# A change to a kernel

A Trainium2 kernel in Tile for eight cores. Each change is traced through the code before it is run; then its result is given, and at the end why.

## The inputs

From the reference program:

~~~python
kernel_name = 'mk_xattn_ffn_d1_seqx_r4_b780c4'
~~~

The reference program's inputs, by name, type and shape, before any split over the cores:

~~~text
x: bfloat16 [1, 2048, 256]
ctx_1024: bfloat16 [1, 1601, 256]
L0_xattn_Wq: bfloat16 [256, 256]
L0_xattn_bq: bfloat16 [256]
L0_xattn_Wk: bfloat16 [256, 256]
L0_xattn_bk: bfloat16 [256]
L0_xattn_Wv: bfloat16 [256, 256]
L0_xattn_bv: bfloat16 [256]
L0_xattn_Wo: bfloat16 [256, 256]
L0_xattn_bo: bfloat16 [256]
L0_ffn_w1: bfloat16 [1024, 256]
L0_ffn_b1: bfloat16 [1024]
L0_ffn_w2: bfloat16 [256, 1024]
L0_ffn_b2: bfloat16 [256]
~~~

## The kernel

This version passes the check below.

~~~python
import concourse.bass as bass
from concourse import mybir
from concourse.kernels.custom_comms.operand import get_peer_info
from concourse.libnrt import PhysicalAddress, logical_to_physical_core_id
from concourse.masks import make_identity
A = mybir.ActivationFunctionType
O = mybir.AluOpType
X = mybir.AxisListType.X
f32 = mybir.dt.float32
bf = mybir.dt.bfloat16
i32 = mybir.dt.int32
f16 = mybir.dt.float16
PSUM = bass.MemoryType.PSUM
S = 1601
NB = 13
NCH = 32
LAST = S - 12 * 128
MAGIC = 1536.0
BIG = 2.0**80
EPS = 1e-5
FLOOR1 = 256e-5 * EPS
FLOOR2 = 1e-5 * EPS**0.5
GROUPS = [list(range(8))]
def input_shard_spec():
    ax = ("core_a", "core_b", "hbm")
    return {
        "x": (None, ax, None),
        "L0_ffn_w1": (ax, None),
        "L0_ffn_w2": (None, ax),
    }
def kernel(tc, ins, outs):
    nc = tc.nc
    x, ctx = ins["x"], ins["ctx_1024"]
    wq, wk, wv, wo = (ins["L0_xattn_W" + c] for c in "qkvo")
    bq, bv, bo = (ins["L0_xattn_b" + c] for c in "qvo")
    w1, b1, w2, b2 = (ins["L0_ffn_" + n] for n in ("w1", "b1", "w2", "b2"))
    out = outs[0]
    with tc.sbuf_pool(name="sb", bufs=1) as p:
        def T(shape, dt, name):
            return p.tile(shape, dt, name=name)
        xs = T([128, 2, 256], bf, "xs")
        nc.sync.dma_start(out=xs[:], in_=x[0].rearrange("(p t) d -> p t d", t=2))
        brow = T([1, 3, 256], bf, "brow")
        wq_s = T([128, 2, 256], bf, "wq_s")
        wk_s = T([128, 2, 256], bf, "wk_s")
        nc.sync.dma_start(out=wq_s[:], in_=wq[:, :].rearrange("(k p) d -> p k d", p=128))
        nc.sync.dma_start(out=wk_s[:], in_=wk[:, :].rearrange("(k p) d -> p k d", p=128))
        cx = T([128, NB, 256], bf, "cx")
        for c in range(3):
            nc.sync.dma_start(
                out=cx[:, 4 * c : 4 * c + 4, :],
                in_=ctx[0, 512 * c : 512 * c + 512, :].rearrange("(j p) d -> p j d", p=128),
            )
            if c == 0:
                nc.sync.dma_start(out=brow[:, 0, :], in_=bq[None, :])
        nc.sync.dma_start(out=cx[:LAST, 12, :], in_=ctx[0, 1536:S, :])
        w1s = T([128, 256], bf, "w1s")
        w2s = T([128, 2, 128], bf, "w2s")
        nc.sync.dma_start(out=w1s[:], in_=w1[:, :])
        nc.sync.dma_start(out=w2s[:], in_=w2[:, :].rearrange("(k p) f -> p k f", p=128))
        wo_s = T([128, 2, 256], bf, "wo_s")
        wv_s = T([128, 2, 256], bf, "wv_s")
        nc.sync.dma_start(out=wo_s[:], in_=wo[:, :].rearrange("(k p) d -> p k d", p=128))
        nc.sync.dma_start(out=wv_s[:], in_=wv[:, :].rearrange("(k p) d -> p k d", p=128))
        nc.sync.dma_start(out=brow[:, 1, :], in_=bv[None, :])
        nc.sync.dma_start(out=brow[:, 2, :], in_=bo[None, :])
        b1r = T([128, 1024], bf, "b1r")
        nc.sync.dma_start(out=b1r[:], in_=b1[None, :].to_broadcast([128, 1024]))
        b2b = T([128, 256], bf, "b2b")
        G = nc.gpsimd
        idb = T([128, 128], bf, "idb")
        make_identity(nc, idb[:])
        warm = T([128, 512], bf, "warm")
        nc.vector.addr_align(256, offset=206, max_nops=0)
        nc.vector.memset(warm[:], 0.0)
        tiny = T([128, 1], f32, "tiny")
        nc.scalar.activation(out=tiny[:], in_=warm[:, 0:1], func=A.Exp)
        mhalf = T([128, 2], f32, "mhalf")
        nc.vector.memset(mhalf[:], -0.5)
        magic = T([128, 1], f32, "magic")
        nc.vector.memset(magic[:], MAGIC)
        phalf = T([128, 1], f32, "phalf")
        nc.vector.memset(phalf[:], 0.5)
        mone = T([128, 1], f32, "mone")
        nc.vector.memset(mone[:], -1.0)
        nmagic = T([128, 1], f32, "nmagic")
        nc.vector.memset(nmagic[:], -MAGIC)
        onesb = T([128, 128], bf, "onesb")
        nc.vector.memset(onesb[:], 1.0)
        onesf = T([128, 128], f32, "onesf")
        nc.vector.memset(onesf[:], 1.0)
        idh = T([128, 128], f16, "idh")
        nbig = T([128, 128], bf, "nbig")
        ctxT = [T([128, 2, 512 if c < 3 else LAST], bf, f"ctxT{c}") for c in range(4)]
        xnT = [T([128, 2, 128], bf, f"xnT{t}") for t in range(2)]
        wqk = T([128, 2, 256], bf, "wqk")
        qb = T([128, 2], f32, "qb")
        qT = [T([128, 2, 128], bf, f"qT{t}") for t in range(2)]
        part = T([128, 2], f32, "part")
        junk = T([128, 256], f32, "junk")
        tot = T([128, 2], f32, "tot")
        totg = T([128, 8, 2], f32, "totg")
        wraw = T([128, 512], bf, "wraw")
        bcol = T([128, 4], bf, "bcol")
        woT = T([128, 2, 256], bf, "woT")
        wvo = T([128, 2, 256], bf, "wvo")
        bsum = T([128, 256], f32, "bsum")
        slot = T([128, 512], bf, "slot")
        every = T([128, 8, 512], bf, "every")
        xn = [T([128, 256], bf, f"xn{t}") for t in range(2)]
        rs = [T([128, 1], f32, f"rs{t}") for t in range(2)]
        mv = [T([128, 2], f32, f"mv{t}") for t in range(2)]
        P = [[T([128, 512 if c < 3 else LAST], bf, f"P{t}{c}") for c in range(4)] for t in range(2)]
        E = [T([128, 512 if c < 3 else LAST], f32, f"E{c}") for c in range(4)]
        MK = [T([128, 512 if c < 3 else LAST], bf, f"MK{c}") for c in range(4)]
        M8 = [T([128, 32], f32, f"M8{t}") for t in range(2)]
        NM = [T([128, 1], f32, f"NM{t}") for t in range(2)]
        FL = T([128, NCH], bf, "FL")
        FI = T([1, 4], i32, "FI")
        FX = T([128, 2], bf, "FX")
        cand = [T([128, NCH, 8], f32, f"cand{t}") for t in range(2)]
        cand2 = T([128, NCH * 8], f32, "cand2")
        rsum = [T([128, 4], f32, f"rsum{t}") for t in range(2)]
        res = [T([128, 7, 256], bf, f"res{t}") for t in range(2)]
        wk1 = T([128, S], f32, "wk1")
        wk2 = T([128, S], f32, "wk2")
        wkp = T([128, S], bf, "wkp")
        cnt = T([128, 1], f32, "cnt")
        pp_cm = tc.psum_pool(name="ps", bufs=1)
        pp = pp_cm.__enter__()
        def B(tag, shape, dt):
            return pp.tile(shape, dt, name="p" + tag, tag=tag, bufs=1)
        ENG = {mybir.EngineType.PE, mybir.EngineType.Activation, mybir.EngineType.DVE, mybir.EngineType.Pool}
        with tc.manual_schedule(engines=ENG):
            pwarm = B("x", [128, 512], f32)
            def dummy(n):
                for i in range(n):
                    nc.tensor.matmul(pwarm[:], warm[:, 0:128], warm[:], start=True, stop=True)
            def lnstat(t):
                st = T([128, 6], f32, f"st{t}")
                nc.vector.bn_stats(out=st[:], in_=xs[:, t, :])
                nc.vector.bn_aggr(out=mv[t][:], in_=st[:])
                nc.vector.tensor_scalar(out=rs[t][:], in0=mv[t][:, 1:2], scalar1=EPS, scalar2=None, op0=O.add)
                G.tensor_tensor(out=rs[t][:], in0=rs[t][:], in1=mhalf[:, 0:1], op=O.pow)
            pcs = {}
            def ctx_t(c, half=None):
                if half is None:
                    pc = B(("a2", "x", "b1", "x")[c], [128, 2, 512], bf)
                    js, off = range(4 if c < 3 else 1), 0
                else:
                    pc = B(("a2", "a1")[half], [128, 2, 256], bf)
                    js, off = range(2 * half, 2 * half + 2), 256 * half
                for j in js:
                    rows = 128 if c < 3 else LAST
                    for k in range(2):
                        nc.tensor.transpose(
                            pc[:, k, j * 128 - off : j * 128 - off + rows],
                            cx[:rows, 4 * c + j, k * 128 : (k + 1) * 128],
                            idb[:rows, :rows],
                        )
                pcs[c, half] = pc
            def ctx_e(c, eng, half=None):
                w = 512 if c < 3 else LAST
                pc = pcs[c, half]
                d = slice(0, w) if half is None else slice(256 * half, 256 * half + 256)
                src = pc[:, :, :w] if half is None else pc[:]
                if eng == "v":
                    nc.vector.tensor_copy(out=ctxT[c][:, :, d], in_=src)
                else:
                    nc.scalar.activation(out=ctxT[c][:, :, d], in_=src, func=A.Copy)
            def xn_(t):
                nc.vector.tensor_scalar(
                    out=xn[t][:], in0=xs[:, t, :], scalar1=mv[t][:, 0:1], scalar2=rs[t][:],
                    op0=O.subtract, op1=O.mult,
                )
            pxt, pqs = {}, {}
            def xn_t(t):
                pxt[t] = B("b2", [128, 2, 128], bf)
                for k in range(2):
                    nc.tensor.transpose(pxt[t][:, k, :], xn[t][:, k * 128 : (k + 1) * 128], idb[:])
            def proj(t):
                for j in range(2):
                    pq = pqs[t, j] = B(("b0", "r" if t == 0 else "x")[j], [128, 128], f32)
                    for k in range(2):
                        nc.tensor.matmul(
                            pq[:], wqk[:, k, j * 128 : (j + 1) * 128], xnT[t][:, k, :], start=k == 0, stop=k == 1
                        )
            def qt(t, engs):
                for j in range(2):
                    if engs[j] == "v":
                        nc.vector.tensor_scalar(
                            out=qT[t][:, j, :], in0=pqs[t, j][:], scalar1=1.0 / 16, scalar2=qb[:, j : j + 1],
                            op0=O.mult, op1=O.add,
                        )
                    else:
                        nc.scalar.activation(
                            out=qT[t][:, j, :], in_=pqs[t, j][:], func=A.Identity, scale=1.0 / 16,
                            bias=qb[:, j : j + 1],
                        )
            SC = [[None] * 4, [None] * 4]
            def score(t, c):
                w = 512 if c < 3 else LAST
                if c < 3:
                    tl = B("ab"[t] + str(c), [128, 512], f32)
                    SC[t][c] = tl[:, :]
                else:
                    SC[t][c] = R[:, 65 * t : 65 * t + 65]
                parts = [slice(0, 256), slice(256, 512)] if (t, c) == (0, 0) else [slice(0, w)]
                for i, d in enumerate(parts):
                    for k in range(2):
                        nc.tensor.matmul(
                            SC[t][c][:, d], qT[t][:, k, :], ctxT[c][:, k, d], start=k == 0 and i == 0, stop=k == 1,
                            skip_group_check=True,
                        )
            def scan_steps(t, c):
                n = 10 if c < 3 else 2
                w = 512 if c < 3 else LAST
                for i in range(n):
                    lo, hi = w * i // n, w * (i + 1) // n
                    nc.vector.max(out=cand[t][:, 10 * c + i, :], in_=SC[t][c][:, lo:hi])
                    yield
            def scan(t, c):
                for _ in scan_steps(t, c):
                    pass
            def top32(t):
                m8 = M8[t]
                src = cand[t][:].rearrange("p a b -> p (a b)")
                nc.vector.max(out=m8[:, 0:8], in_=src)
                yield
                for r in range(3):
                    nc.vector.match_replace(
                        out=cand2[:], in_to_replace=m8[:, 8 * r : 8 * r + 8], in_values=src, imm_value=-3.0e38
                    )
                    yield
                    src = cand2[:]
                    nc.vector.max(out=m8[:, 8 * r + 8 : 8 * r + 16], in_=src)
                    if r < 2:
                        yield
            def hidden(t):
                nc.vector.tensor_scalar(
                    out=FL[:], in0=cand[t][:, :, 7], scalar1=M8[t][:, 31:32], scalar2=None, op0=O.is_gt, op1=O.add,
                    accum_out=FX[:, t : t + 1],
                )
            dummy(4)
            dummy(2)
            lnstat(0)
            lnstat(1)
            G.tensor_scalar(out=nbig[:], in0=idb[:], scalar1=-BIG, scalar2=None, op0=O.mult)
            G.dma_start(out=b2b[:], in_=b2[None, :].to_broadcast([128, 256]))
            pw = B("r", [128, 2, 256], f32)
            for i in range(2):
                for o in range(2):
                    nc.tensor.matmul(
                        pw[:, i, :], wq_s[:, o, i * 128 : (i + 1) * 128], wk_s[:, o, :], start=o == 0, stop=o == 1
                    )
            nc.scalar.activation(out=wqk[:], in_=pw[:], func=A.Copy)
            xn_(0)
            pm = B("b1", [128, 512], f32)
            for i in range(2):
                nc.tensor.matmul(
                    pm[:, i : i + 1], brow[:, 0, i * 128 : (i + 1) * 128], onesb[0:1, 0:1], start=True, stop=True
                )
            nc.vector.tensor_copy(out=bcol[:, 0:2], in_=pm[:, 0:2])
            xn_t(0)
            nc.vector.tensor_copy(out=xnT[0][:], in_=pxt[0][:])
            for j in range(2):
                for o in range(2):
                    nc.tensor.matmul(
                        pm[:, 4 + j : 5 + j], wk_s[:, o, j * 128 : (j + 1) * 128], bcol[:, o : o + 1],
                        start=o == 0, stop=o == 1,
                    )
            nc.vector.tensor_scalar(out=qb[:], in0=pm[:, 4:6], scalar1=1.0 / 16, scalar2=None, op0=O.mult)
            ctx_t(0, 0)
            ctx_e(0, "v", 0)
            proj(0)
            ctx_t(0, 1)
            qt(0, "sv")
            ctx_e(0, "v", 1)
            xn_(1)
            ctx_t(1)
            ctx_e(1, "s")
            score(0, 0)
            ctx_t(2)
            xn_t(1)
            ctx_e(2, "s")
            scan(0, 0)
            score(0, 1)
            ctx_t(3)
            score(0, 2)
            nc.scalar.activation(out=xnT[1][:], in_=pxt[1][:], func=A.Copy)
            ctx_e(3, "s")
            proj(1)
            qt(1, "ss")
            R = B("r", [128, 512], f32)
            score(1, 3)
            score(0, 3)
            pt = B("x", [128, 512], bf)
            for k in range(2):
                nc.tensor.transpose(pt[:, k * 128 : k * 128 + 128], w1s[:, k * 128 : (k + 1) * 128], idb[:])
                nc.tensor.transpose(pt[:, 256 + k * 128 : 384 + k * 128], w2s[:, k, :], idb[:])
            nc.scalar.activation(out=junk[:], in_=w1s[:], func=A.Abs, accum_out=part[:, 0:1])
            nc.scalar.activation(out=junk[:], in_=w2s[:], func=A.Abs, accum_out=part[:, 1:2])
            nc.scalar.activation(out=wraw[:], in_=pt[:], func=A.Copy)
            scan(0, 1)
            scan(0, 2)
            scan(0, 3)
            scan_b = [scan_steps(1, c) for c in range(4)]
            next(scan_b[3])
            g_0 = top32(0)
            next(g_0)
            score(1, 0)
            pm = B("b2", [128, 512], f32)
            nc.tensor.matmul(pm[:, 0:2], onesf[:], part[:], start=True, stop=True)
            for i in range(2):
                nc.tensor.matmul(
                    pm[:, 2 + i : 3 + i], brow[:, 1, i * 128 : (i + 1) * 128], onesb[0:1, 0:1], start=True, stop=True
                )
            nc.scalar.activation(out=tot[:], in_=pm[:, 0:2], func=A.Copy)
            nc.scalar.activation(out=bcol[:, 2:4], in_=pm[:, 2:4], func=A.Copy)
            pt = B("x", [128, 2, 256], bf)
            for k in range(2):
                for c in range(2):
                    nc.tensor.transpose(
                        pt[:, k, c * 128 : c * 128 + 128], wo_s[:, c, k * 128 : (k + 1) * 128], idb[:]
                    )
            nc.scalar.activation(out=woT[:], in_=pt[:], func=A.Copy)
            nc.scalar.activation(out=NM[0][:], in_=M8[0][:, 0:1], func=A.Copy, scale=-1.0)
            score(1, 1)
            score(1, 2)
            pv = B("x", [128, 2, 256], f32)
            for k in range(2):
                for o in range(2):
                    nc.tensor.matmul(
                        pv[:, k, :], wv_s[:, o, k * 128 : (k + 1) * 128], woT[:, o, :], start=o == 0, stop=o == 1
                    )
            nc.scalar.activation(out=wvo[:], in_=pv[:], func=A.Copy)
            pb_ = R[:, 256:512]
            for o in range(2):
                nc.tensor.matmul(
                    pb_, bcol[:, 2 + o : 3 + o].to_broadcast([128, 128]), woT[:, o, :], start=False, stop=False,
                    skip_group_check=True,
                )
            nc.tensor.matmul(pb_, onesb[0:1, :], brow[:, 2, :], start=False, stop=True, skip_group_check=True)
            nc.scalar.activation(out=bsum[:], in_=pb_, func=A.Copy)
            def maskexp(t, cs):
                for c in cs:
                    nc.scalar.activation(out=MK[c][:], in_=SC[t][c], func=A.Relu, scale=-1.0, bias=M8[t][:, 31:32])
                    nc.tensor.matmul(SC[t][c], nbig[:], MK[c][:], start=False, stop=True, skip_group_check=True)
            def expsum(t, c):
                nc.scalar.activation(
                    out=P[t][c][:], in_=SC[t][c], func=A.Exp, bias=NM[t][:], accum_out=rsum[t][:, c : c + 1]
                )
            def keep_warm(n, bank="x"):
                pd = B(bank, [128, 512], f32)
                for i in range(n):
                    nc.tensor.matmul(pd[:], warm[:, 0:128], warm[:], start=True, stop=True)
            def one_scan():
                for g_ in scan_b:
                    try:
                        next(g_)
                        return True
                    except StopIteration:
                        pass
                return False
            def run(*gs):
                gs = list(gs)
                while gs:
                    for g_ in list(gs):
                        try:
                            next(g_)
                        except StopIteration:
                            gs.remove(g_)
            one_scan()
            for _ in g_0:
                one_scan()
            maskexp(0, range(4))
            while one_scan():
                pass
            Z = [[T([128, 1], f32, f"z{t}_{i}") for i in range(32)] for t in range(2)]
            def fill():
                hidden(0)
                yield
                nc.vector.tensor_copy(out=idh[:], in_=idb[:])
                yield
                nc.vector.tensor_reduce(out=Z[0][26][:], in_=rsum[0][:], axis=X, op=O.add)
                yield
                nc.vector.reciprocal(out=Z[0][27][:], in_=Z[0][26][:])
            def expe(c):
                nc.scalar.activation(out=E[c][:], in_=SC[1][c], func=A.Exp, bias=NM[1][:])
            g_t = top32(1)
            next(g_t)
            for c in range(4):
                expsum(0, c)
            nc.scalar.activation(out=NM[1][:], in_=M8[1][:, 0:1], func=A.Copy, scale=-1.0)
            run(g_t, fill())
            keep_warm(2)
            with tc.collective(replica_groups=GROUPS, shared_outs=[totg[:]], sems=1) as cc:
                inc = cc.remote_dma_broadcast_einops(totg[:], tot[:], remote_sem=cc.sems[0], repeat="R p f -> S p R f")
                cc.wait_inc(cc.sems[0], inc, acquire=[totg[:]])
            ws = T([128, 2], f32, "ws")
            ws4 = T([128, 4, 2], f32, "ws4")
            G.tensor_tensor(out=ws4[:], in0=totg[:, 0:4, :], in1=totg[:, 4:8, :], op=O.add)
            G.tensor_tensor(out=ws4[:, 0:2, :], in0=ws4[:, 0:2, :], in1=ws4[:, 2:4, :], op=O.add)
            G.tensor_tensor(out=ws[:], in0=ws4[:, 0, :], in1=ws4[:, 1, :], op=O.add)
            G.tensor_scalar(out=ws[:], in0=ws[:], scalar1=1.0 / 262144, scalar2=1e-5, op0=O.mult, op1=O.max)
            wsk = T([128, 1], f32, "wsk")
            G.tensor_scalar(out=wsk[:], in0=ws[:, 0:1], scalar1=1.0 / 256, scalar2=None, op0=O.mult)
            winv = T([128, 1], f32, "winv")
            idw = T([128, 128], f32, "idw")
            G.tensor_tensor(out=winv[:], in0=wsk[:], in1=mone[:], op=O.pow)
            hi = T([128, 2], f32, "hi")
            lo = T([128, 2], f32, "lo")
            G.tensor_scalar(out=hi[:], in0=ws[:], scalar1=0.5, scalar2=None, op0=O.mult)
            G.tensor_scalar(out=lo[:], in0=ws[:], scalar1=-0.5, scalar2=None, op0=O.mult)
            tn = T([128, 512], bf, "tn")
            xb = T([128, 2, 256], f32, "xb")
            for i in range(2):
                d = slice(256 * i, 256 * i + 256)
                G.tensor_scalar(out=slot[:, d], in0=wraw[:, d], scalar1=hi[:, i : i + 1], scalar2=None, op0=O.is_gt)
                G.tensor_scalar(out=tn[:, d], in0=wraw[:, d], scalar1=lo[:, i : i + 1], scalar2=None, op0=O.is_lt)
            G.tensor_tensor(out=slot[:, 0:512], in0=slot[:, 0:512], in1=tn[:], op=O.subtract)
            with tc.collective(replica_groups=GROUPS, shared_outs=[every[:]], sems=1) as cc:
                inc = cc.remote_dma_broadcast_einops(every[:], slot[:], remote_sem=cc.sems[0], repeat="R p f -> S p R f")
                G.tensor_scalar(out=idw[:], in0=idb[:], scalar1=winv[:], scalar2=None, op0=O.mult)
                for t in range(2):
                    G.tensor_tensor(out=xb[:, t, :], in0=xs[:, t, :], in1=bsum[:], op=O.add)
                cc.wait_inc(cc.sems[0], inc, acquire=[every[:]])
            w1T = every[:, :, 0:256].rearrange("p r (k f) -> p k r f", k=2)
            w2T = every[:, :, 256:512]
            ys = [T([128, 256], bf, f"y{t}") for t in range(2)]
            TG = [("a0", "a1", "a2", "x"), ("b0", "b1", "b2", "r")]
            PT = [T([128, NB, 128], bf, f"PT{t}") for t in range(2)]
            D = [{} for _ in range(2)]
            sqj = T([128, 256], bf, "sqj")
            x1s = [T([128, 256], f32, f"x1{t}") for t in range(2)]
            x1bs = [T([128, 256], f32, f"x1b{t}") for t in range(2)]
            cens = [T([128, 256], f32, f"cen{t}") for t in range(2)]
            q1s = [T([128, 256], f16, f"q1{t}") for t in range(2)]
            q1Ts = [T([128, 2, 128], bf, f"q1T{t}") for t in range(2)]
            dgs = [T([128, 128], bf, f"dg{t}") for t in range(2)]
            ges = [T([128, 1025], f32, f"ge{t}") for t in range(2)]
            sqs = [T([128, 512], bf, f"sq{h}") for h in range(2)]
            q2s = [T([128, 1024], f16, f"q2{t}") for t in range(2)]
            q2Ts = [T([128, 8, 128], bf, f"q2T{t}") for t in range(2)]
            V = nc.vector
            def pt_t(t, c):
                if c < 3:
                    D[t]["pb", c] = B(TG[t][c], [128, 5, 128], bf)
                pb = D[t]["pb", min(c, 2)]
                if c < 3:
                    for j in range(4):
                        nc.tensor.transpose(pb[:, j, :], P[t][c][:, j * 128 : j * 128 + 128], idb[:])
                else:
                    pb = D[t]["pb", 3] = pb[:, 4, :] if t == 0 else B("a2", [128, 128], bf)
                    nc.tensor.transpose(pb[:LAST, :], P[t][3][:], idb[:])
            def pt_e(t, c, eng):
                pb = D[t]["pb", c]
                prs = [(PT[t][:, 4 * c : 4 * c + 4, :], pb[:, 0:4, :])]
                if c == 2:
                    prs.append((PT[t][:LAST, 12, :], D[t]["pb", 3][:LAST, :]))
                for o_, i_ in prs:
                    if eng == "v":
                        V.tensor_copy(out=o_, in_=i_)
                    else:
                        nc.scalar.activation(out=o_, in_=i_, func=A.Copy)
            uTs = [T([128, 2, 128], bf, f"uT{t}") for t in range(2)]
            def attn(t, c, pu=None, js=None):
                js = js or range(4 * c, 4 * c + 4 if c < 2 else NB)
                if pu is None and js[0] == 0:
                    D[t]["pu"] = B(TG[t][0], [128, 2, 128], f32)
                pu = D[t]["pu"] if pu is None else pu
                for j in js:
                    rows = 128 if j < 12 else LAST
                    for dk in range(2):
                        nc.tensor.matmul(
                            pu[:, dk, :], cx[:rows, j, dk * 128 : (dk + 1) * 128], PT[t][:rows, j, :],
                            start=j == 0 and dk == 0, stop=j == NB - 1 and dk == 1, skip_group_check=True,
                        )
            def ut(t, eng):
                if eng == "v":
                    V.tensor_copy(out=uTs[t][:], in_=D[t]["pu"][:])
                else:
                    nc.scalar.activation(out=uTs[t][:], in_=D[t]["pu"][:], func=A.Copy)
            vx = [T([128, 2, 256], bf, f"vx{i}") for i in range(2)]
            pvx = {}
            def vals(h):
                pb = pvx[h] = B(("x", "a2")[h], [128, 2, 256], f32)
                for i in range(2):
                    n = 256 * h + 128 * i
                    for k in range(2):
                        nc.tensor.matmul(
                            pb[:, i, :], ctxT[2][:, k, n : n + 128], wvo[:, k, :], start=k == 0, stop=k == 1
                        )
            def vals_e(h):
                nc.scalar.activation(out=vx[h][:], in_=pvx[h][:], func=A.Copy)
            def attn_v():
                D[1]["pa"] = B(TG[1][1], [128, 512], f32)
                for j in (10, 11, 8, 9):
                    nc.tensor.matmul(
                        D[1]["pa"][:, 0:256], PT[1][:, j, :], vx[j // 2 - 4][:, j % 2, :], start=j == 10, stop=False
                    )
            def proj_o(t, first=True):
                if first:
                    D[t]["pa"] = B(TG[t][1], [128, 512], f32)
                for k in range(2):
                    nc.tensor.matmul(
                        D[t]["pa"][:, 0:256], uTs[t][:, k, :], wvo[:, k, :], start=k == 0 and first, stop=k == 1
                    )
            def s_rinv(t):
                V.tensor_reduce(out=Z[t][26][:], in_=rsum[t][:], axis=X, op=O.add)
                V.reciprocal(out=Z[t][27][:], in_=Z[t][26][:])
            def s_x1(t):
                V.scalar_tensor_tensor(
                    out=x1s[t][:], in0=D[t]["pa"][:, 0:256], scalar=Z[t][27][:], in1=xb[:, t, :], op0=O.mult, op1=O.add,
                    accum_out=Z[t][6][:],
                )
            def s_cen(t):
                V.tensor_scalar(
                    out=cens[t][:], in0=x1s[t][:], scalar1=256.0, scalar2=Z[t][6][:], op0=O.mult, op1=O.subtract
                )
            def s_cmax(t):
                V.tensor_reduce(out=Z[t][8][:], in_=cens[t][:], axis=X, op=O.max, apply_absolute_value=True)
            def s_var(t):
                nc.scalar.activation(
                    out=sqj[:], in_=cens[t][:], func=A.Square, scale=1.0 / 4096, accum_out=Z[t][7][:]
                )
            def s_sd(t):
                z = Z[t]
                G.tensor_scalar(
                    out=z[9][:], in0=z[7][:], scalar1=1.0 + EPS, scalar2=EPS**2, op0=O.mult, op1=O.add
                )
                G.tensor_tensor(out=z[10][:], in0=z[9][:], in1=phalf[:], op=O.pow)
            def s_a1(t):
                z = Z[t]
                V.reciprocal(out=z[15][:], in_=z[10][:])
                G.tensor_scalar(
                    out=dgs[t][:], in0=idw[:], scalar1=z[12][:], scalar2=z[10][:], op0=O.mult, op1=O.mult
                )
                G.tensor_scalar(
                    out=z[13][:], in0=z[11][:], scalar1=z[15][:], scalar2=wsk[:], op0=O.mult, op1=O.mult
                )
            def s_q1(t):
                z = Z[t]
                V.tensor_scalar(
                    out=z[11][:], in0=z[8][:], scalar1=FLOOR1, scalar2=1.0 / 127, op0=O.max, op1=O.mult
                )
                V.reciprocal(out=z[12][:], in_=z[11][:])
                V.tensor_scalar(out=q1s[t][:], in0=cens[t][:], scalar1=z[12][:], scalar2=MAGIC, op0=O.mult, op1=O.add)
            def s_x1b(t):
                G.tensor_tensor(out=x1bs[t][:], in0=x1s[t][:], in1=b2b[:], op=O.add)
            def s_q1p(t):
                pb = D[t]["p1"] = B(TG[t][1], [128, 2, 128], f16)
                for k in range(2):
                    nc.tensor.transpose(pb[:, k, :], q1s[t][:, k * 128 : (k + 1) * 128], idh[:])
            def s_q1t(t, eng):
                pb = D[t]["p1"]
                if eng == "v":
                    V.tensor_scalar(out=q1Ts[t][:], in0=pb[:], scalar1=-MAGIC, scalar2=None, op0=O.add)
                else:
                    nc.scalar.activation(out=q1Ts[t][:], in_=pb[:], func=A.Identity, bias=nmagic[:])
            def ffn1(t, h):
                ph = D[t]["ph", h] = B(TG[t][2 + h], [128, 512], f32)
                for k in range(2):
                    nc.tensor.matmul(
                        ph[:], q1Ts[t][:, k, :], w1T[:, k, 4 * h : 4 * h + 4, :], start=k == 0, stop=False
                    )
            def ffn1b(t, h):
                nc.tensor.matmul(
                    D[t]["ph", h][:], dgs[t][:], b1r[:, 512 * h : 512 * h + 512], start=False, stop=True
                )
            def gelu(t, h):
                d = slice(512 * h, 512 * h + 512)
                nc.scalar.activation(out=ges[t][:, d], in_=D[t]["ph", h][:], func=A.Gelu, scale=Z[t][13][:])
            def gsq(t, h, eng="s"):
                d = slice(512 * h, 512 * h + 512)
                if eng == "s":
                    nc.scalar.activation(
                        out=sqs[h][:], in_=ges[t][:, d], func=A.Square, scale=1.0 / 32, accum_out=Z[t][18 + h][:]
                    )
                else:
                    V.scalar_tensor_tensor(
                        out=sqs[h][:], in0=ges[t][:, d], scalar=1.0 / 1024, in1=ges[t][:, d], op0=O.mult, op1=O.mult,
                        accum_out=Z[t][18 + h][:],
                    )
            def gmax(t, h):
                V.tensor_reduce(
                    out=(Z[t][17][:], ges[t][:, 1024:1025])[h == 0], in_=ges[t][:, 512 * h : 512 + 513 * h],
                    axis=X, op=O.max, apply_absolute_value=True,
                )
            def s_q2(t):
                z = Z[t]
                V.tensor_scalar(
                    out=z[22][:], in0=z[17][:], scalar1=FLOOR2, scalar2=1.0 / 127, op0=O.max, op1=O.mult
                )
                yield
                V.reciprocal(out=z[25][:], in_=z[22][:])
            def s_ms(t):
                z = Z[t]
                V.tensor_scalar(out=z[20][:], in0=z[18][:], scalar1=EPS, scalar2=z[19][:], op0=O.add, op1=O.add)
                yield
                G.tensor_tensor(out=z[21][:], in0=z[20][:], in1=mhalf[:, 0:1], op=O.pow)
            def s_q2b(t, cols):
                z = Z[t]
                n = 0
                for eng, w in cols:
                    if eng in "vg":
                        (V if eng == "v" else G).tensor_scalar(
                            out=q2s[t][:, n : n + w], in0=ges[t][:, n : n + w], scalar1=z[25][:], scalar2=MAGIC,
                            op0=O.mult, op1=O.add,
                        )
                    else:
                        nc.scalar.activation(
                            out=q2s[t][:, n : n + w], in_=ges[t][:, n : n + w], func=A.Identity, scale=z[25][:],
                            bias=magic[:],
                        )
                    n += w
            def s_a2(t):
                z = Z[t]
                V.tensor_scalar(
                    out=z[30][:], in0=z[21][:], scalar1=z[22][:], scalar2=ws[:, 1:2], op0=O.mult, op1=O.mult
                )
            def s_q2p(t, h):
                pb = D[t]["p2", h] = B(TG[t][h], [128, 4, 128], f16)
                for r in range(4):
                    nc.tensor.transpose(pb[:, r, :], q2s[t][:, 512 * h + 128 * r : 512 * h + 128 * r + 128], idh[:])
            def s_q2t(t, h, lo, hi, eng):
                src = D[t]["p2", h][:, lo - 4 * h : hi - 4 * h, :]
                if eng == "v":
                    V.tensor_scalar(out=q2Ts[t][:, lo:hi, :], in0=src, scalar1=-MAGIC, scalar2=None, op0=O.add)
                else:
                    nc.scalar.activation(out=q2Ts[t][:, lo:hi, :], in_=src, func=A.Identity, bias=nmagic[:])
            def ffn2(t, lo, hi):
                if lo == 0:
                    D[t]["pf"] = B(TG[t][2], [128, 512], f32)
                for r in range(lo, hi):
                    nc.tensor.matmul(
                        D[t]["pf"][:, 0:256], q2Ts[t][:, r, :], w2T[:, r, :], start=r == 0, stop=r == 7
                    )
            def s_y(t):
                V.scalar_tensor_tensor(
                    out=ys[t][:], in0=D[t]["pf"][:, 0:256], scalar=Z[t][30][:], in1=x1bs[t][:], op0=O.mult, op1=O.add
                )
            def stt(c):
                V.scalar_tensor_tensor(
                    out=P[1][c][:], in0=SC[1][c], scalar=M8[1][:, 31:32], in1=E[c][:],
                    op0=O.is_ge, op1=O.mult, accum_out=rsum[1][:, c : c + 1],
                )
            def recount(t):
                for c in range(4):
                    w = 512 if c < 3 else LAST
                    sc = B(("a0", "a2", "b2", "r")[c], [128, 512], f32)[:, :w]
                    for k in range(2):
                        nc.tensor.matmul(sc, qT[t][:, k, :], ctxT[c][:, k, :], start=k == 0, stop=k == 1)
                    nc.scalar.activation(out=wk1[:, 512 * c : 512 * c + w], in_=sc, func=A.Copy)
                V.tensor_scalar(
                    out=wkp[:], in0=wk1[:], scalar1=M8[t][:, 31:32], scalar2=-32.0, op0=O.is_ge, op1=O.add,
                    accum_out=cnt[:],
                )
                pc = B("x", [128, 512], f32)
                nc.tensor.matmul(pc[0:1, 0:1], onesf[:, 0:1], cnt[:], start=True, stop=True)
                nc.scalar.activation(out=FI[:, 3:4], in_=pc[0:1, 0:1], func=A.Copy)
            def redo(t):
                src = wk1
                V.max(out=M8[t][:, 0:8], in_=src[:])
                for r in range(3):
                    V.match_replace(
                        out=wk2[:], in_to_replace=M8[t][:, 8 * r : 8 * r + 8], in_values=src[:], imm_value=-3.0e38
                    )
                    src = wk2
                    V.max(out=M8[t][:, 8 * r + 8 : 8 * r + 16], in_=src[:])
                nc.scalar.activation(out=NM[t][:], in_=M8[t][:, 0:1], func=A.Copy, scale=-1.0)
                nc.scalar.activation(out=wk2[:], in_=wk1[:], func=A.Exp, bias=NM[t][:])
                V.scalar_tensor_tensor(
                    out=wkp[:], in0=wk1[:], scalar=M8[t][:, 31:32], in1=wk2[:], op0=O.is_ge, op1=O.mult,
                    accum_out=Z[t][26][:],
                )
                V.reciprocal(out=Z[t][27][:], in_=Z[t][26][:])
                for lo, hi in ((0, 8), (8, 13)):
                    pb = B("x", [128, 8, 128], bf)
                    for j in range(lo, hi):
                        rows = 128 if j < 12 else LAST
                        nc.tensor.transpose(pb[:rows, j - lo, :], wkp[:, 128 * j : 128 * j + rows], idb[:])
                    n = min(hi, 12) - lo
                    nc.scalar.activation(out=PT[t][:, lo : lo + n, :], in_=pb[:, 0:n, :], func=A.Copy)
                nc.scalar.activation(out=PT[t][:LAST, 12, :], in_=pb[:LAST, 4, :], func=A.Copy)
                pu = D[t]["pu"] if t else B("a0", [128, 2, 128], f32)
                for c in range(3):
                    attn(t, c, pu)
                nc.scalar.activation(out=uTs[t][:], in_=pu[:], func=A.Copy)
                for k in range(2):
                    nc.tensor.matmul(
                        D[t]["pa"][:, 0:256], uTs[t][:, k, :], wvo[:, k, :], start=k == 0, stop=k == 1
                    )
                if t == 0:
                    s_x1(0)
                    s_cen(0)
                    s_cmax(0)
                    s_var(0)
            E_ = mybir.EngineType
            def flags(i):
                return nc.values_load(
                    FI[0:1, i : i + 1], engines=[E_.PE, E_.Activation, E_.DVE, E_.Pool], min_val=0, max_val=1 << 18,
                    skip_runtime_bounds_check_because="only compared with zero",
                )
            for c in range(4):
                pt_t(0, c)
            pt_e(0, 0, "s")
            pt_e(0, 1, "s")
            expe(0)
            stt(0)
            pt_e(0, 2, "s")
            expe(1)
            hidden(1)
            stt(1)
            expe(2)
            stt(2)
            attn(0, 0)
            attn(0, 1)
            vals(0)
            attn(0, 2)
            pt_t(1, 0)
            pf_ = B("a1", [128, 512], f32)
            nc.tensor.matmul(pf_[0:1, 0:2], onesb[:, 0:1], FX[:], start=True, stop=True)
            for t in range(2):
                nc.tensor.matmul(pf_[0:1, 2:3], onesb[:, 0:1], FX[:, t : t + 1], start=t == 0, stop=t == 1)
            nc.scalar.activation(out=FI[:, 0:3], in_=pf_[0:1, 0:3], func=A.Copy)
            pt_e(1, 0, "s")
            ut(0, "s")
            expe(3)
            vals(1)
            vals_e(1)
            pt_t(1, 1)
            pt_e(1, 1, "v")
            attn(1, 0, js=range(0, 2))
            proj_o(0)
            stt(3)
            pt_t(1, 2)
            attn(1, 0, js=range(2, 4))
            pt_t(1, 3)
            pt_e(1, 2, "s")
            vals_e(0)
            s_x1(0)
            V.tensor_reduce(out=Z[1][26][:], in_=rsum[1][:], axis=X, op=O.add)
            V.reciprocal(out=Z[1][27][:], in_=Z[1][26][:])
            s_cen(0)
            attn(1, 1)
            attn(1, 2, js=(12,))
            rv = flags(2)
            ut(1, "s")
            attn_v()
            proj_o(1, False)
            s_cmax(0)
            s_var(0)
            with tc.If(rv > 0):
                for t in range(2):
                    rt = flags(t)
                    with tc.If(rt > 0):
                        recount(t)
                        ru = flags(3)
                        with tc.If(ru > 0):
                            redo(t)
            nc.scalar.activation(out=tiny[:], in_=E[3][:, 0:1], func=A.Gelu)
            s_q1(0)
            s_sd(0)
            s_x1(1)
            s_q1p(0)
            s_q1t(0, "v")
            s_a1(0)
            s_cen(1)
            s_cmax(1)
            s_var(1)
            keep_warm(2, "b0")
            ffn1(0, 0)
            ffn1b(0, 0)
            gelu(0, 0)
            ffn1(0, 1)
            s_q1(1)
            s_sd(1)
            s_a1(1)
            ffn1b(0, 1)
            s_q1p(1)
            s_q1t(1, "v")
            gelu(0, 1)
            gmax(0, 0)
            ffn1(1, 0)
            ffn1b(1, 0)
            s_x1b(0)
            s_x1b(1)
            gmax(0, 1)
            ffn1(1, 1)
            ffn1b(1, 1)
            keep_warm(1, "a2")
            gsq(0, 0)
            gsq(0, 1)
            gelu(1, 0)
            gelu(1, 1)
            g_q = s_q2(0)
            next(g_q)
            g_m = s_ms(0)
            run(g_q)
            s_q2b(0, (("v", 512), ("g", 512)))
            gmax(1, 0)
            run(g_m)
            s_q2p(0, 0)
            s_q2p(0, 1)
            s_q2t(0, 0, 0, 4, "s")
            s_q2t(0, 1, 4, 8, "s")
            gmax(1, 1)
            run(s_q2(1))
            s_q2b(1, (("v", 512), ("g", 512)))
            gsq(1, 0)
            gsq(1, 1)
            ffn2(0, 0, 8)
            s_q2p(1, 0)
            s_q2p(1, 1)
            s_a2(0)
            s_q2t(1, 0, 0, 4, "v")
            s_y(0)
            run(s_ms(1))
            s_q2t(1, 1, 4, 8, "v")
            s_a2(1)
            ffn2(1, 0, 8)
            s_y(1)
        pp_cm.__exit__(None, None, None)
        ov = out[0].rearrange("(r p t) d -> t p r d", r=8, t=2)
        with tc.collective(replica_groups=GROUPS, shared_outs=[r_[:] for r_ in res], sems=2) as cc:
            cc.wait_entry_barrier(synchronizes=[])
            for t in range(2):
                for arm in tc.SwitchCoreId([mybir.EngineType.Pool, mybir.EngineType.SP], n=128):
                    r = arm.logical % 8
                    cores = [
                        PhysicalAddress.from_phys(
                            logical_to_physical_core_id(arm.logical - r + i), node_id=arm.node_id_4
                        )
                        for i in range(8)
                    ]
                    if r == 0:
                        nc.sync.dma_start(out=ov[t][:, 0], in_=ys[t][:])
                        total = sum(get_peer_info(c, arm.pa).peer_dma_mask.bit_count() for c in cores[1:])
                        cc.wait_inc(cc.sems[t], total, acquire=[res[t][:]])
                        nc.sync.dma_start(out=ov[t][:, 1:8], in_=res[t][:])
                    else:
                        peer = get_peer_info(arm.pa, cores[0])
                        cc.remote_dma(
                            res[t][:, r - 1, :], ys[t][:], remote_sem=cc.sems[t], pid=peer.peer_pid,
                            routing_id=peer.peer_routing_id, dma_engine_mask=peer.peer_dma_mask,
                        )
~~~

## The check

Each version is built for the chip and then run in the instruction-level simulator with its race detector on. The run must end, and the outputs must be finite and agree with the reference within bounds. A version can fail by a data race, a semaphore race, a deadlock, NaN or inf, wrong values, a read of memory that it has not written, or a refusal by the build. The simulator fills memory that was never written with NaN and refuses most reads of bytes that still belong to an earlier tile. Tile gives a tile its slot at its first write; tiles of one tag take their slots in the order in which the code first writes them, while other ready work may be reordered; a deadlock over slots is found when the kernel is built. The race detector takes semaphore waits and drains, with what follows from them, as order. Queue order serves between TensorE's matmuls and transposes, except in the row-tile case below; on another engine it does not order a compute instruction's write after an earlier compute instruction's read, whatever the distance. It also counts as data races, when nothing orders them, two engines on one PSUM bank and 32-partition quadrant, reads included; two matmuls from different row tiles of one tiling mode into one bank and quadrant; and two Pool instructions in which different Q7 cores both read or both write the same 16 partitions, the cores being counted from each operand's start partition. A wait on an engine's compute instruction covers its earlier compute instructions. Most reads of SBUF or PSUM bytes last written under another tensor's name are refused, padding included.

## Change 1, to the kernel above

~~~diff
--- before.py
+++ after.py
@@ -451,7 +451,7 @@
                     for j in range(4):
                         nc.tensor.transpose(pb[:, j, :], P[t][c][:, j * 128 : j * 128 + 128], idb[:])
                 else:
-                    pb = D[t]["pb", 3] = pb[:, 4, :] if t == 0 else B("a2", [128, 128], bf)
+                    pb = D[t]["pb", 3] = pb[:, 4, :] if t == 0 else B("r", [128, 128], bf)
                     nc.tensor.transpose(pb[:LAST, :], P[t][3][:], idb[:])
             def pt_e(t, c, eng):
                 pb = D[t]["pb", c]
@@ -484,7 +484,7 @@
             vx = [T([128, 2, 256], bf, f"vx{i}") for i in range(2)]
             pvx = {}
             def vals(h):
-                pb = pvx[h] = B(("x", "a2")[h], [128, 2, 256], f32)
+                pb = pvx[h] = B(("x", "a1")[h], [128, 2, 256], f32)
                 for i in range(2):
                     n = 256 * h + 128 * i
                     for k in range(2):
@@ -501,7 +501,7 @@
                     )
             def proj_o(t, first=True):
                 if first:
-                    D[t]["pa"] = B(TG[t][1], [128, 512], f32)
+                    D[t]["pa"] = B("a2", [128, 512], f32)
                 for k in range(2):
                     nc.tensor.matmul(
                         D[t]["pa"][:, 0:256], uTs[t][:, k, :], wvo[:, k, :], start=k == 0 and first, stop=k == 1
@@ -594,9 +594,9 @@
                 )
                 yield
                 V.reciprocal(out=z[25][:], in_=z[22][:])
-            def s_ms(t):
+            def s_ms(t, eng=V):
                 z = Z[t]
-                V.tensor_scalar(out=z[20][:], in0=z[18][:], scalar1=EPS, scalar2=z[19][:], op0=O.add, op1=O.add)
+                eng.tensor_scalar(out=z[20][:], in0=z[18][:], scalar1=EPS, scalar2=z[19][:], op0=O.add, op1=O.add)
                 yield
                 G.tensor_tensor(out=z[21][:], in0=z[20][:], in1=mhalf[:, 0:1], op=O.pow)
             def s_q2b(t, cols):
@@ -648,7 +648,7 @@
             def recount(t):
                 for c in range(4):
                     w = 512 if c < 3 else LAST
-                    sc = B(("a0", "a2", "b2", "r")[c], [128, 512], f32)[:, :w]
+                    sc = B(("a0", "a1", "b2", "r")[c], [128, 512], f32)[:, :w]
                     for k in range(2):
                         nc.tensor.matmul(sc, qT[t][:, k, :], ctxT[c][:, k, :], start=k == 0, stop=k == 1)
                     nc.scalar.activation(out=wk1[:, 512 * c : 512 * c + w], in_=sc, func=A.Copy)
@@ -714,20 +714,20 @@
             stt(1)
             expe(2)
             stt(2)
+            vals(0)
             attn(0, 0)
             attn(0, 1)
-            vals(0)
+            vals(1)
             attn(0, 2)
             pt_t(1, 0)
-            pf_ = B("a1", [128, 512], f32)
+            pf_ = B("a2", [128, 512], f32)
             nc.tensor.matmul(pf_[0:1, 0:2], onesb[:, 0:1], FX[:], start=True, stop=True)
             for t in range(2):
                 nc.tensor.matmul(pf_[0:1, 2:3], onesb[:, 0:1], FX[:, t : t + 1], start=t == 0, stop=t == 1)
+            pt_e(1, 0, "s")
             nc.scalar.activation(out=FI[:, 0:3], in_=pf_[0:1, 0:3], func=A.Copy)
-            pt_e(1, 0, "s")
             ut(0, "s")
             expe(3)
-            vals(1)
             vals_e(1)
             pt_t(1, 1)
             pt_e(1, 1, "v")
@@ -797,10 +797,11 @@
             g_q = s_q2(0)
             next(g_q)
             g_m = s_ms(0)
+            next(g_m)
             run(g_q)
             s_q2b(0, (("v", 512), ("g", 512)))
+            run(g_m)
             gmax(1, 0)
-            run(g_m)
             s_q2p(0, 0)
             s_q2p(0, 1)
             s_q2t(0, 0, 0, 4, "s")
@@ -816,8 +817,8 @@
             s_a2(0)
             s_q2t(1, 0, 0, 4, "v")
             s_y(0)
-            run(s_ms(1))
-            s_q2t(1, 1, 4, 8, "v")
+            s_q2t(1, 1, 4, 8, "s")
+            run(s_ms(1, G))
             s_a2(1)
             ffn2(1, 0, 8)
             s_y(1)
~~~

### Trace

1. The hunks in order.
 - `pt_t`: the tile for t=1, c=3 moves from tag a2 to r.
 - `vals`: `pvx[1]` moves from a2 to a1.
 - `proj_o`: `D[0]["pa"]` moves from a1 (`TG[0][1]`) to a2. For t=1 it is called with `first=False`, so nothing changes there.
 - `s_ms`: gains an `eng=V` argument for the add that writes `z[20]`.
 - `recount`: the c=1 score tile moves from a2 to a1.
 - Main sequence: `vals(0)` goes ahead of `attn(0, 0)`, `vals(1)` goes between `attn(0, 1)` and `attn(0, 2)`, `pf_` moves from a1 to a2, and `pt_e(1, 0, "s")` goes ahead of the FI copy.
 - FFN of t=0: `next(g_m)` goes before `run(g_q)`, and `run(g_m)` goes before `gmax(1, 0)`.
 - Tail: `s_q2t(1, 1, 4, 8, ...)` moves from Vector to Scalar, and `s_ms(1, G)` puts the add on Pool.

2. Tag r. The old tile is `R`, holding `SC[0][3]` (0:65), `SC[1][3]` (65:130) and `pb_` (256:512). Its last readers are `expsum(0, 3)`, the bsum copy, `expe(3)` and `stt(3)`. The text has `expe(3)`, `vals_e(1)`, `pt_t(1, 1)`, ..., `stt(3)`, `pt_t(1, 2)`, `attn(1, 0, js=range(2, 4))`, `pt_t(1, 3)`. Is there a later use of `R`? `recount` makes its own tile under r, and neither `redo` nor `fill` names SC. The transpose also needs `P[1][3]`, which `stt(3)` writes, so the wait on Vector exists anyway. No cycle: `stt(3)` needs `E[3]`, `SC[1][3]` and `M8[1]`, all independent of `pt_t(1, 2)` and `pt_t(1, 3)`.

3. Contents of the new r tile. `nc.tensor.transpose(pb[:LAST, :], P[t][3][:], idb[:])` writes 65 partitions by 128 columns. `pt_e(1, 2, "s")` reads `D[t]["pb", 3][:LAST, :]`, the same 65 by 128, so no byte of `R` is read under the new name. The next r tiles are `recount` c=3 and `ffn1(1, 1)` (`TG[1][3]`), both after `pt_e(1, 2, "s")`. Closed.

4. Tag a1. Its sequence is now `SC[0][1]`, then `pb(0,1)` from `pt_t(0, 1)`, `pvx[1]`, `recount`'s c=1 tile inside the If, `p1` of t=0, and `p2(0,1)`.
 - `pb(0,1)` is read by `pt_e(0, 1, "s")`, before `vals(1)`.
 - `pvx[1]` is read by `vals_e(1)`, right after `expe(3)` and before the If. No other a1 tile starts between `vals(1)` and `vals_e(1)`: `pf_` and `proj_o(0)` are now a2, and `pt_t(1, *)` uses b0, b1, b2 and r.
 - `recount` copies its tile out by `out=wk1[...]` before moving on, and `s_q1p(0)` follows the If.
 Closed.

5. Tag a2. Its sequence is `SC[0][2]`, `pb(0,2)` with its fifth block, `pf_`, `D[0]["pa"]`, `ph(0,0)`, `keep_warm(1, "a2")`, `pf` of t=0.
 - `pb(0,2)` and its block 4 are both read in `pt_e(0, 2, "s")`, well before `pf_`.
 - `pf_` is read by the FI copy, which precedes `proj_o(0)` in the text.
 - `D[0]["pa"]` lives until `s_x1(0)`, the one inside `redo(0)` included. Would a recount overwrite it? Its tags are now a0, a1, b2, r, plus x for the count and for redo's transposes. None is a2, so `D[0]["pa"]` survives. Had the c=1 tag stayed a2, it would have clashed; the hunk moves it.
 - `ffn1(0, 0)` takes a2 (`TG[0][2]`) after the If.
 Closed.

6. Live tiles at the If against recount's tags: `D[1]["pu"]` is in b0, `D[1]["pa"]` in b1 and `D[0]["pa"]` in a2. a0 held `pu` of t=0, read by `ut(0, "s")`; b2 and r were read by `pt_e(1, 2, "s")`; x held `pvx[0]`, read by `vals_e(0)`. All these reads come before the If. `redo(1)` reuses `D[1]["pu"]`, and b0 is not taken until `keep_warm(2, "b0")`. Disjoint.

7. Tag x and the early `vals(0)`. The old x tile is the `keep_warm(2)` tile, with no reader and PE as its only writer. `vals(0)` reads `ctxT[2]` and `wvo`, written long before. x is next taken in the If or by `ffn1(0, 1)`, after `vals_e(0)`. `attn_v` reads `vx[1]` for j=10,11 and `vx[0]` for j=8,9; both copies precede it in the text.

8. Accumulation bits. Does `vals(1)`, placed inside the open group of `attn(0)`, clear that group's bits? The Trainium skill limits a `first_mm` clear to the one 2 KiB bank of the output; `pu` of t=0 is in a0 and `pvx[1]` in a1. Inside `vals(1)`, the i=1 start comes after the i=0 pair is finished, and clearing leaves the data. In `pf_`, the start on column 2 clears bits of columns 0:2, already final. `proj_o(0)` starts with k=0 in a2, after `pf_` was read. Sums keep their values.

9. Scalar and PE order in the middle part. Scalar runs `expe(2)`, `pt_e(1, 0)`, FI copy, `ut(0)`, `expe(3)`, `vals_e(1)`. PE runs `vals(0)`, `attn(0, 0)`, `attn(0, 1)`, `vals(1)`, `attn(0, 2)`, `pt_t(1, 0)`, `pf_`, `pt_t(1, 1)`, `attn(1, 0)`, `proj_o(0)`. Each Scalar step reads PE work that waits only on earlier Scalar steps: `pt_t(1, 0)` needs `expe(0)` and `stt(0)`, `pf_` needs `hidden(1)`, and `attn(0, 2)` needs `pt_e(0, 2)`. No loop between the queues. `attn(1, 0)` takes b0 after `pt_e(1, 0)`.

10. Bank sharing across engines: could two engines touch one bank × quadrant unordered? Each tag's successive tiles are separated by the slot release, and within a tile the readers depend on the PE writes. `R`'s Scalar reader `expe(3)` and Vector reader `stt(3)` are ordered by `E[3]`. In the tail, `s_q2t(1, 0)` on Vector reads b0, `s_q2t(1, 1)` on Scalar reads b1, and `s_y(0)` reads a2, all separate banks. Closed.

11. `s_ms(0)` split. `next(g_m)` emits the Vector add of `z[18]` and `z[19]`, written by `gsq(0, 0)` and `gsq(0, 1)`, both earlier in the text. `run(g_m)` then emits the Pool pow and ends the generator. Vector now waits for `gsq(0, 1)` before the reciprocal that feeds `s_q2b(0)`; Scalar reaches `gsq(0, 1)` without needing `z[25]` (its next two steps are the geluses of t=1). `z[21]` of t=0 is read by `s_a2(0)`, later. No cycle.

12. `s_ms(1, G)`. `V = nc.vector` is bound before `def s_ms`, so the default resolves. The Pool operands `z[18]`, `z[19]` and `z[20]` are `[128, 1]` f32 in SBUF, so the rule that Pool cannot reach PSUM is kept. Pool already runs `tensor_scalar` with pointer scalars (`s_a1`) and with a mixed pointer and immediate pair (`s_q2b`); this one has the same operand kinds, with two adds. The following pow reads `z[20]` in the same partitions, and Tile supplies the dependency. Both Pool instructions start at partition 0, so each core keeps its own 16. The inputs come from `gsq(1, 0)` and `gsq(1, 1)`, earlier on Scalar.

13. `s_q2t(1, 1, 4, 8, "s")`. It is `A.Identity` with `bias=nmagic[:]`, fp16 PSUM in, bf16 out; the integers within ±127 are exact in bf16. `q2Ts[1][:, 4:8, :]` is written whole and read by `ffn2(1, 0, 8)`. Scalar's earlier entries, `gsq(1, *)`, need only `ges[1]`. `s_q2p(1, 0)` and `s_q2p(1, 1)` wait for the q2 halves on Vector and Pool, both issued earlier. Closed.

14. Nothing was found that fails. The riskiest new access is `pt_t(1, 3)` taking bank r from `R`; `stt(3)`, written before it and producing its operand, closes it. Second is `D[0]["pa"]` in a2 across the If, closed by the recount tag a1. Forecast: the build and the run complete with the reference values.

Verdict before the run: it passes the check (chance of passing: 92 in 100).

### Result

The version passed the check.

## Why change 1 passed

A near version deadlocked:

~~~text
concourse.bass_interp.DeadlockException: Deadlock detected!
Tile pa2_741 (needed by I-742, InstMatmult from kernel.py::653) is waiting for a slot of tag 'a2' of pool 'ps' (bufs=1); all of that tag's slots are held by pa2_681.
If the tiles on a line above must be live at the same time, raise bufs= for their tag or give some of them another tag.
Core 0, ins I-743, InstMatmult from kernel.py::653 deadlocked waiting for instruction I-742, InstMatmult from kernel.py::653 to start in instruction I-743
Core 0, ins I-744, InstActivation from kernel.py::654 deadlocked waiting for instruction I-743, InstMatmult from kernel.py::653 to complete in instruction I-744
[cut]
~~~

From that version to this one:

~~~diff
--- before.py
+++ after.py
@@ -649,5 +649,5 @@
                 for c in range(4):
                     w = 512 if c < 3 else LAST
-                    sc = B(("a0", "a2", "b2", "r")[c], [128, 512], f32)[:, :w]
+                    sc = B(("a0", "a1", "b2", "r")[c], [128, 512], f32)[:, :w]
                     for k in range(2):
                         nc.tensor.matmul(sc, qT[t][:, k, :], ctxT[c][:, k, :], start=k == 0, stop=k == 1)
~~~

The place most easily broken is tag a2. The change moves `D[t]["pa"] = B("a2", [128, 512], f32)` into it, and that tile is held from `proj_o(0)` to the end of the outer If, since `s_x1(0)` is traced again inside `redo(0)` and reads `D[t]["pa"][:, 0:256]` there. With `bufs=1`, any other a2 tile first written inside that If waits for a slot that cannot yet be freed.

`recount` opens such tiles ahead of `redo`. Its tag list `("a0", "a1", "b2", "r")` keeps the c=1 tile out of a2. Bank a1 is free at that point: its previous tile, `pvx[1]`, was last read by `vals_e(1)`, written before the If, and `s_q1p(0)` takes a1 only after it.

The near version differs only in `"a2"` at that place. Its message says pa2_741, needed by a matmul, waits for tag a2 while pa2_681 holds all its slots. By the hunk header, kernel.py::653 is the matmul in `recount`, so pa2_741 is the `sc` tile for c=1, the only one there in a2; pa2_681 is the a2 tile opened before it, `D[0]["pa"]`. The matmul at I-743 waits for I-742, and the activation at I-744 waits for I-743, which fits the copy to `wk1`. The deciding rule, one slot per tag held until the last access, comes from the message and the code. The build found the cycle, so the program was never run.

On a chip. No chip run of this version is shown, and a pass in the simulator leaves that open.

The trace in hindsight. The forecast was right. Steps 5 and 6 decided it: step 5 says "Had the c=1 tag stayed a2, it would have clashed; the hunk moves it", which is the near version's deadlock, though it calls the damage an overwrite: "Would a recount overwrite it?" The true outcome is a wait for a slot that is never freed.

Step 4's list "Its sequence is now `SC[0][1]`, then `pb(0,1)`" is also false as a full list: `ctx_t(0, 1)` takes a1 first through `("a2", "a1")[half]`. That tile is read by `ctx_e(0, "v", 1)`, long before the moved lines. Step 5's list for a2 has the same gap: `ctx_t(0, 0)` takes a2 before `SC[0][2]`, and `ctx_e(0, "v", 0)` reads it early. Step 9's "waits only on earlier Scalar steps" is not exact either, since `stt(0)` and `hidden(1)`, which it names, run on Vector; no loop follows from that.

The pass settles the doubts over tags a1, a2, r and x.

To carry over. When a tile that stays live across a conditional block moves to another single-slot tag, check every tag opened inside that block against the new tag.
